# A change to a kernel

A Trainium2 kernel in raw Bass. Each change is traced through the code before it is run; then its result is given, and at the end why.

## The inputs

From the reference program:

~~~python
kernel_name = 'mk_audio_tower_d1_tok_audfeat512_r4_ba0586'
~~~

The reference program's inputs, by name, type and shape:

~~~text
x: float32 [16, 8008, 1]
L0_tok_W: float32 [128, 64]
L0_tok_pos_embed: float32 [1, 250, 128]
L0_attn_A: float32 [2, 128, 16]
L0_attn_D_skip: float32 [2, 128]
L0_attn_WB: float32 [2, 128, 16]
L0_attn_bB: float32 [2, 16]
L0_attn_WC: float32 [2, 128, 16]
L0_attn_bC: float32 [2, 16]
L0_attn_Wdt: float32 [2, 128, 128]
L0_attn_bdt: float32 [2, 128]
L0_attn_Wlin: float32 [2, 128, 128]
L0_attn_blin: float32 [2, 128]
L0_attn_Wdec: float32 [128, 128]
L0_attn_bdec: float32 [128]
L0_ffn_Wr: float32 [128, 8]
L0_ffn_br: float32 [8]
L0_ffn_W1: float32 [8, 128, 512]
L0_ffn_b1: float32 [8, 512]
L0_ffn_W2: float32 [8, 512, 128]
L0_ffn_b2: float32 [8, 128]
~~~

## The kernel

This version passes the check below. Parts that the changes do not touch are left out, as marked.

~~~python
import numpy as np
import concourse.bass as bass
from concourse import mybir
from contextlib import ExitStack
SEQS, LENGTH, CHANNELS, STATES, LAYERS = 16, 249, 128, 16, 2
PATCH, STRIDE = 64, 32
EXPERTS, HIDDEN, TOP = 8, 512, 2
PER_TILE = 2
TOK = PER_TILE * LENGTH
TILES = SEQS // PER_TILE
TOKENS = SEQS * LENGTH
SLOTS = TILES * LAYERS
GROUPS = CHANNELS // (128 // STATES)
GCH = CHANNELS // GROUPS
BANK = 512
CHUNK = 125
CHUNKS = 4
CHUNK_TOK = [125, 125, 125, TOK - 3 * CHUNK]
FCH = HIDDEN // 128
EPS = 1e-5
CAP = -(-TOKENS // 128) * 128 + 128
BLOCKS = (TOKENS * TOP) // 128 + EXPERTS
SPARE = EXPERTS * CAP
FEWEST = -(-TOKENS * TOP // 128)
QUEUE_ROWS = SPARE + (BLOCKS - FEWEST) * 128
ROW = CHANNELS + 1
RESULT = TILES * CHUNKS * CHUNK
NOWHERE = 1 << 20
UP, DOWN = HIDDEN + FCH, HIDDEN + CHANNELS
def audio_tower(nc, x_rows, w_tok, pos, a_cols, w_dt, w_b, w_c, w_lin, w_dec, vecs, w_r, b_r, w_up, w_down,
                spread, gather, eye, before, small, places, out):
    f32, f32r, bf16, i32 = mybir.dt.float32, mybir.dt.float32r, mybir.dt.bfloat16, mybir.dt.int32
    queue = nc.dram_tensor("queue", (QUEUE_ROWS, ROW), f32, kind="Internal").ap()
    results = nc.dram_tensor("results", (TOP * RESULT, CHANNELS), f32, kind="Internal").ap()
    ALU, ACT, AX = mybir.AluOpType, mybir.ActivationFunctionType, mybir.AxisListType
    with ExitStack() as ctx:
        def sb(name, shape, dt=f32):
            return ctx.enter_context(nc.sbuf_tensor(name, shape, dt))
        def sem(name):
            return ctx.enter_context(nc.semaphore(name))
        rows = sb("rows", [PATCH, SEQS, LENGTH])
        wtok = sb("wtok", [PATCH, CHANNELS])
# ... lines 43 to 51 left out
        NV = 14
        vec = sb("vec", [128, NV])
        bdt, bbr, bcr, dsk, bln = (lambda l, k=k: vec[:, 2 * k + l:2 * k + l + 1] for k in range(5))
        bdec, epsc, zero, one = (vec[:, 10 + k:11 + k] for k in range(4))
        spread_in = sb("spread_in", [128, 8, 128])
        spreadr = sb("spreadr", [128, 8, 128], f32r)
        gath = sb("gath", [128, 4, 32])
        mean_w = sb("mean_w", [128, 128])
# ... lines 60 to 67 stand in the diff
        sml = sb("sml", [128, 6 * EXPERTS])
        first_of = sml[:, 0:8]
        region = sml[:, 8:16]
        valid = sml[0:CHUNK, 16:20]
        number = sml[:, 20:21]
        spare = sml[:, 21:22]
        expert = sml[:, 24:32]
        plc = sb("plc", [CHUNK, TOP, CHUNKS])
        hT = sb("hT", [128, TILES * TOK])
        Y = [sb(f"Y{l}", [128, TOK]) for l in range(LAYERS)]
        B = [sb(f"B{p}", [128, TOK]) for p in range(2)]
        C = [sb(f"C{p}", [128, TOK]) for p in range(2)]
        S_dt = [sb(f"S_dt{p}", [128, 2, TOK], f32r) for p in range(2)]
        S_dx = [sb(f"S_dx{p}", [128, 2, TOK], f32r) for p in range(2)]
        decay = [sb(f"decay{k}", [128, PER_TILE, LENGTH]) for k in range(4)]
        state = [sb(f"state{k}", [128, TOK]) for k in range(4)]
        hc_all = sb("hc_all", [128, 8 * TOK])
        hc = [hc_all[:, k * TOK:(k + 1) * TOK] for k in range(8)]
        cen_w = sb("cen_w", [128, 128])
        dskip = sb("dskip", [128, LAYERS, 128])
        act_y = sb("act_y", [128, TOK])
        lin1 = sb("lin1", [128, TOK])
        zpre = sb("zpre", [128, TOK])
        zexp = sb("zexp", [128, TOK])
        dt = sb("dt", [128, TOK])
        dx = sb("dx", [128, TOK])
        dt_hi, dt_lo, dx_hi, dx_lo = (sb(n, [128, TOK], f32r) for n in ("dt_hi", "dt_lo", "dx_hi", "dx_lo"))
        cen = sb("cen", [128, TOK])
        sq = sb("sq", [128, TOK])
        rstd = sb("rstd", [128, TOK])
        h_s = sb("h_s", [128, CHUNKS * CHUNK])
        rcen = sb("rcen", [128, TOK])
        rsq = sb("rsq", [128, TOK])
        rrstd = sb("rrstd", [128, TOK])
        xn = sb("xn", [128, CHUNKS * CHUNK])
        E3 = [CHUNK, CHUNKS, EXPERTS]
        prob = sb("prob", E3)
        small_k = sb("small_k", [CHUNK, CHUNKS])
        top = sb("top", [CHUNK, TOP, CHUNKS])
        key = sb("key", [CHUNK, CHUNKS])
        same = sb("same", E3)
        hot = [sb(f"hot{j}", E3) for j in range(TOP)]
        left = sb("left", E3)
        taken = sb("taken", E3, bf16)
        fill = sb("fill", [128, EXPERTS])
        seat = sb("seat", E3)
        pick = sb("pick", E3)
        seat_f = sb("seat_f", [CHUNK, TOP, CHUNKS])
        seats = sb("seats", [CHUNK, TOP, CHUNKS], i32)
        staged = sb("staged", [CHUNK, TOP, CHUNKS, ROW])
        gates = sb("gates", [CHUNK, TILES, TOP, CHUNKS])
        htok = sb("htok", [CHUNK, TILES, CHUNKS * CHANNELS])
        padding = sb("padding", [128, ROW])
        ends = sb("ends", [128, EXPERTS], i32)
        tab8 = [sb(f"tab8{k}", [128, EXPERTS]) for k in range(5)]
# ... lines 123 to 129 stand in the diff
        xT = [sb(f"xT{b}", [128, 128]) for b in range(2)]
        ysb = [sb(f"ysb{b}", [128, CHANNELS]) for b in range(2)]
        def lay(store, at, n, parts=128):
            return [store[0:parts, at + b * n:at + (b + 1) * n] for b in range(2)]
# ... lines 134 to 141 stand in the diff
        def up_out(b, f):
            at = (2 * b + f // 2) * BANK + 128 * (f % 2)
            return psum[:, at:at + 128]
        DT, DX, NSUM, POST, PRE = 0, 2, 5, 6, 7
        param_in, tok_in, moe_in = sem("param_in"), sem("tok_in"), sem("moe_in")
        consts = sem("consts")
        rep_dt, rep_dx = sem("rep_dt"), sem("rep_dx")
        exp_done, b_done, scan_done = sem("exp_done"), sem("b_done"), sem("scan_done")
        hc_done, nsum_done = sem("hc_done"), sem("nsum_done")
        diag_done, abs_done, zexp_done, zlog_done = (sem(n) for n in ("diag_done", "abs_done", "zexp_done", "zlog_done"))
        relu_done, lin_done, linb_done = sem("relu_done"), sem("lin_done"), sem("linb_done")
        dec_done, resid_done = sem("dec_done"), sem("resid_done")
        tok_done, h_done, cenm_done, cen_done = sem("tok_done"), sem("h_done"), sem("cenm_done"), sem("cen_done")
        sq_done, var_done, ln_done, rstd_done, y0_done = (sem(n) for n in ("sq_done", "var_done", "ln_done", "rstd_done", "y0_done"))
        wdt_done, z_done, dt_done, dx_done = (sem(n) for n in ("wdt_done", "z_done", "dt_done", "dx_done"))
        hi_done, dtlo_done, dxlo_done, s_in = sem("hi_done"), sem("dtlo_done"), sem("dxlo_done"), sem("s_in")
        wb_done, b_ready, wc_done, c_ready = (sem(n) for n in ("wb_done", "b_ready", "wc_done", "c_ready"))
        (r_cenm, r_cen, r_sq, r_var, r_ln, r_rstd, r_xn, r_logit, r_shift, r_pexp, r_step, r_mask, r_prefix, r_seats,
         r_trh, r_htok, r_trx, r_staged, r_places) = (sem("r_" + n) for n in (
             "cenm", "cen", "sq", "var", "ln", "rstd", "xn", "logit", "shift", "pexp", "step", "mask", "prefix", "seats",
             "trh", "htok", "trx", "staged", "places"))
# ... lines 163 to 176 stand in the diff
                slot(2 * t - 1, layer=0, after=(t - 2, 1), project=(2 * t, 1, 2 * t - 2), late=False, embed=t + 1 if a else None,
                     route=(t - 2, None, t - 3 if b else None))
                if c:
                    slot(2 * t, layer=1, after=(t, 0), project=(2 * t + 1, 0, t + 2), late=False, embed=None,
                         route=(None, t - 2, t - 3 if b else None))
            slot(0, layer=0, after=None, project=(1, 0, 2), late=True, embed=1)
            slot(1, layer=0, after=(0, 0), project=(2, 1, 1), late=True, embed=2)
            slot(2, layer=1, after=(1, 0), project=(3, 0, 3), late=False, embed=None)
            pair(2, True, False, True)
            with engine.Fori(3, TILES - 1) as t:
# ... lines 187 to 193 left out
        def parity_of(h, layer):
            return h % 2 if isinstance(h, int) else 1 - layer
# ... lines 196 to 199 left out
        def tile_of(tensor, t):
            return tensor[:, bass.ds(t * TOK, TOK)]
        def early(x, n):
            return isinstance(x, int) and x < n
# ... lines 204 to 218 left out
        def _(sp):
            for dst, src in ((wtok[:], w_tok), (wdt[:], w_dt), (wb16[:], w_b), (wc16[:], w_c), (vec[:], vecs),
                             (acol[:], a_cols), (pos2[:, 0, :], pos), (pos2[:, 1, :], pos), (spread_in[:], spread),
                             (gath[:], gather), (wlin[:], w_lin), (wdec[:], w_dec), (ident[:], eye), (before_in[:], before),
                             (wr[:], w_r), (brr[:], b_r), (sml[:], small), (plc[:, 0, :], places[:, 0, :]), (plc[:, 1, :], places[:, 1, :])):
                sp.dma_start(dst, src).then_inc(param_in, 16)
            sp.dma_start(up_all[:], w_up).then_inc(moe_in, 16)
            sp.dma_start(down_all[:], w_down).then_inc(moe_in, 16)
            sp.wait_ge(pad_set, 2)
            for k in range(BLOCKS - FEWEST):
                sp.dma_start(queue[SPARE + 128 * k:SPARE + 128 * k + 128, :], padding[:]).then_inc(spare_in, 16)
            for k in range(TOK, CHUNKS * CHUNK):
                none = results.rearrange("(a r) d -> a r d", r=CHUNKS * CHUNK)[:, k, :]
                sp.dma_start(none, padding[0:TOP * TILES, 0:CHANNELS]).then_inc(spare_in, 16)
            def place_split(x, par):
                first_hi, second_hi, lo_x = ((2 * x + 1, 2 * x + 2, x + 1) if isinstance(x, int) else
                                             (sp.snap(2 * x + 1), sp.snap(2 * x + 2), sp.snap(x + 1)))
                for n, (S, hi, lo, lo_done) in enumerate(((S_dt, dt_hi, dt_lo, dtlo_done), (S_dx, dx_hi, dx_lo, dxlo_done))):
                    sp.wait_ge(hi_done, (first_hi, second_hi)[n])
                    sp.dma_start(S[par][0:64, 0, :].bitcast(f32), hi[0:64, :].bitcast(f32)).then_inc(s_in, 16)
                    sp.dma_start(S[par][64:128, 1, :].bitcast(f32), hi[64:128, :].bitcast(f32)).then_inc(s_in, 16)
                    sp.wait_ge(lo_done, lo_x)
                    sp.dma_start(S[par][64:128, 0, :].bitcast(f32), lo[0:64, :].bitcast(f32)).then_inc(s_in, 16)
                    sp.dma_start(S[par][0:64, 1, :].bitcast(f32), lo[64:128, :].bitcast(f32)).then_inc(s_in, 16)
# ... lines 243 to 245 left out
                    place_split(project[0], 1 - parity_of(h, layer))
            run_slots(sp, slot)
            sp.wait_ge(pad_set, 3)
            for e in range(EXPERTS):
                end = sp.value_load(ends[0:1, e:e + 1], min_val=0, max_val=SPARE - 128)
                sp.dma_start(queue[bass.ds(end, 128), :], padding[:]).then_inc(padded, 16)
            sp.wait_ge(scattered, 16 * TILES * CHUNKS * TOP)
            sp.wait_ge(padded, 16 * EXPERTS)
# ... lines 254 to 286 stand in the diff
            pool.dma_start(rows[STRIDE:PATCH, :, :], x_rows[:, :, 1:LENGTH + 1]).then_inc(tok_in, 16)
            def low_dt(x):
                pool.wait_ge(hi_done, 2 * x + 1)
                if not early(x, 1):
                    pool.wait_ge(s_in, 128 * x)
                nc.gpsimd.tensor_tensor(dt_lo[:], dt[:], dt_hi[:].bitcast(f32), ALU.subtract).then_inc(dtlo_done, 1)
            low_dt(0)
            def scatter(t, j, k):
                if j == 0 and k == 0:
# ... lines 296 to 298 left out
                    if not isinstance(t, int):
                        nc.gpsimd.tensor_tensor(held[:], ident[0:1, 0:1], ident[0:1, 0:1], ALU.mult)
                n = CHUNK_TOK[k]
                nc.gpsimd.indirect_dma_start(out=queue, out_offset=bass.IndirectOffsetOnAxis(ap=seats[0:n, j, k:k + 1], axis=0),
                                             in_=staged[0:n, j, k, :], in_offset=None).then_inc(scattered, 16)
            def slot(h, layer, after, project, late, embed, route=(None, None, None)):
# ... lines 305 to 307 left out
                for i in range(GROUPS):
                    pool.wait_ge(scan_done, 16 * h + i + 1)
                    if not (early(h, 1) and i < 8):
# ... lines 311 to 314 left out
                    if route[2] is not None and i in at["scatters"]:
                        scatter(route[2], scatter_half(h, layer), at["scatters"].index(i))
            run_slots(pool, slot)
            for k in range(CHUNKS):
                scatter(TILES - 3, 1, k)
            for t in (TILES - 2, TILES - 1):
                for j in range(TOP):
                    for k in range(CHUNKS):
                        scatter(t, j, k)
            def store_rows(b, m, n, before_):
                if before_ is not None:
                    pool.wait_ge(stored[b], before_)
                pool.wait_ge(goes_ready, n)
                nc.gpsimd.tensor_copy(goes_now[b][:], goes[:, bass.ds(m, 1)]).then_inc(goes_set, 1)
                pool.wait_ge(goes_set, n)
                pool.wait_ge(y_ready, n)
                if not isinstance(m, int):
                    nc.gpsimd.tensor_tensor(held[:], ident[0:1, 0:1], ident[0:1, 0:1], ALU.mult)
                nc.gpsimd.indirect_dma_start(out=results, out_offset=bass.IndirectOffsetOnAxis(ap=goes_now[b][:], axis=0),
                                             in_=ysb[b][:], in_offset=None, bounds_check=TOP * RESULT - 1,
                                             oob_is_err=False).then_inc(stored[b], 16)
            for b in range(2):
                store_rows(b, b, b + 1, None)
            with pool.Fori(1, BLOCKS // 2) as j:
                turns, nth = [pool.snap(2 * j), pool.snap(2 * j + 1), pool.snap(2 * j + 2)], pool.snap(16 * j)
                for b in range(2):
                    store_rows(b, turns[b], turns[b + 1], nth)
        @block.scalar
        def _(act):
            nc.scalar.preload_act_table_set("natural_log_exp_and_others")
            act.wait_ge(param_in, 16 * PARAM_DMAS)
            def z_rows(x, layer):
                act.wait_ge(wdt_done, x + 1)
                if not early(x, 1):
                    act.wait_ge(dt_done, x)
                nc.scalar.activation(zpre[:], bank(PRE), ACT.Identity, bias=bdt(layer)).then_inc(z_done, 1)
# ... lines 351 to 359 left out
            def b_rows(x, par, layer):
                act.wait_ge(wb_done, x + 1)
                if not early(x, 2):
                    act.wait_ge(b_done, 16 * (x - 1))
                nc.scalar.activation(B[par][:], bank(PRE), ACT.Identity, bias=bbr(layer)).then_inc(b_ready, 1)
            def c_rows(x, par, layer):
                act.wait_ge(wc_done, x + 1)
                if not early(x, 2):
                    act.wait_ge(hc_done, 16 * (x - 1))
                nc.scalar.activation(C[par][:], bank(PRE), ACT.Identity, bias=bcr(layer)).then_inc(c_ready, 1)
            def high_dt(x):
                act.wait_ge(dt_done, x + 1)
                if not early(x, 1):
                    act.wait_ge(s_in, 128 * x)
                if not early(x, 2):
                    act.wait_ge(exp_done, 16 * (x - 1))
                    act.wait_ge(b_done, 16 * (x - 1))
                nc.scalar.copy(dt_hi[:], dt[:]).then_inc(hi_done, 1)
            def high_dx(x):
                act.wait_ge(dx_done, x + 1)
                nc.scalar.copy(dx_hi[:], dx[:]).then_inc(hi_done, 1)
            def h_rows(t):
                act.wait_ge(tok_done, t + 1)
                nc.scalar.copy(tile_of(hT, t), bank(PRE)).then_inc(h_done, 1)
            def centred(t):
                act.wait_ge(cenm_done, t + 1)
                if not early(t, 1):
                    act.wait_ge(y0_done, t)
                nc.scalar.copy(cen[:], bank(PRE)).then_inc(cen_done, 1)
# ... lines 389 to 391 left out
            def log_variance(t):
                act.wait_ge(var_done, t + 1)
                nc.scalar.activation(rstd[:], bank(PRE), ACT.Ln, bias=epsc).then_inc(ln_done, 1)
# ... lines 395 to 397 left out
            def relu(h):
                act.wait_ge(nsum_done, 4 * h + 4)
                nc.scalar.activation(act_y[:], bank(NSUM), ACT.Relu).then_inc(relu_done, 1)
            def lin_bias(h, layer):
                act.wait_ge(lin_done, h + 1)
                nc.scalar.activation((Y[1], lin1)[layer][:], bank(POST), ACT.Identity, bias=bln(layer)).then_inc(linb_done, 1)
            def residual(t):
                act.wait_ge(dec_done, t + 1)
                if not early(t, 1):
                    act.wait_ge(r_trh, t)
                nc.scalar.activation(h_s[:, 0:TOK], bank(POST), ACT.Identity, bias=bdec).then_inc(resid_done, 1)
            def route_centred(t, k=POST):
                act.wait_ge(r_cenm, t + 1)
                if not early(t, 1):
                    act.wait_ge(r_xn, t)
                nc.scalar.copy(rcen[:], bank(k)).then_inc(r_cen, 1)
# ... lines 414 to 416 left out
            def route_log(t, k=POST):
                act.wait_ge(r_var, t + 1)
                nc.scalar.activation(rrstd[:], bank(k), ACT.Ln, bias=epsc).then_inc(r_ln, 1)
# ... lines 420 to 425 left out
            def route_htok(t):
                act.wait_ge(r_trh, t + 1)
                nc.scalar.copy(htok[:, bass.ds(t, 1), :].rearrange("p t n -> p (t n)"), bank(PRE, 512, CHUNK)).then_inc(r_htok, 1)
            def route_staged(t):
                act.wait_ge(r_trx, t + 1)
                if not early(t, 1):
                    act.wait_ge(scattered, 128 * t)
                for j in range(TOP):
                    nc.scalar.copy(staged[:, j, :, 0:CHANNELS],
                                   bank(PRE, 512, CHUNK).rearrange("p (k d) -> p k d", k=CHUNKS)).then_inc(r_staged, 1)
# ... lines 436 to 450 left out
            def slot(h, layer, after, project, late, embed, route=(None, None, None)):
                at = place(late)
                par = parity_of(h, layer)
                for i in range(GROUPS):
                    act.wait_ge(rep_dt, 16 * h + i + 1)
                    if not (early(h, 1) and i < 4):
                        act.wait_ge(scan_done, 16 * h + i - 3)
                    nc.scalar.activation(decay[i % 4][:, :, 1:LENGTH],
                                         bank(DT + i % 2).rearrange("p (b t) -> p b t", b=PER_TILE)[:, :, 1:LENGTH],
# ... lines 460 to 468 left out
                    if route[0] is not None:
# ... lines 470 to 473 left out
                    if route[1] is not None:
# ... lines 475 to 484 left out
                    if embed is not None:
# ... lines 486 to 527 left out
            route_htok(TILES - 1)
            route_staged(TILES - 1)
            def copy_x(b, n, first=False):
                act.wait_ge(turned, n)
                nc.scalar.copy(xT[b][:], bank(6 + b, 128)).then_inc(xT_ready, 1)
            def relus(b, n):
                act.wait_ge(up_done, n)
                for f in (0, 1):
# ... lines 536 to 561 stand in the diff
            for k in range(4):
                nc.vector.memset(decay[k][:, :, 0:1], 0.0).then_inc(consts, 1)
            nc.vector.memset(padding[:, 0:CHANNELS], 0.0).then_inc(pad_set, 1)
            nc.vector.memset(padding[:, CHANNELS:ROW].bitcast(i32), NOWHERE).then_inc(pad_set, 1)
            nc.vector.memset(h_s[:, TOK:CHUNKS * CHUNK], 0.0).then_inc(consts, 1)
            nc.vector.memset(xn[:, TOK:CHUNKS * CHUNK], 0.0).then_inc(consts, 1)
            nc.vector.memset(onesb[:], 1.0).then_inc(consts, 1)
            dve.wait_ge(param_in, 16 * PARAM_DMAS)
            nc.vector.tensor_copy(beforeb[:], before_in[:]).then_inc(consts, 1)
            nc.vector.tensor_copy(fill[:], region).then_inc(consts, 1)
            nc.vector.tensor_scalar(cen_w[:], ident[:], 1.0 / CHANNELS, None, ALU.subtract).then_inc(consts, 1)
            nc.vector.tensor_copy(spreadr[:], spread_in[:]).then_inc(consts, 1)
            for l in range(LAYERS):
                nc.vector.tensor_scalar(dskip[:, l, :], ident[:], dsk(l), None, ALU.mult).then_inc(consts, 1)
# ... lines 576 to 578 left out
            def normal(t, h):
                dve.wait_ge(rstd_done, t + 1)
                if h is not None:
                    dve.wait_ge(diag_done, h + 1)
                nc.vector.tensor_tensor(Y[0][:], cen[:], rstd[:], ALU.mult).then_inc(y0_done, 1)
            def step(x):
                dve.wait_ge(zlog_done, x + 1)
                if not early(x, 1):
# ... lines 587 to 592 left out
            def low_dx(x):
                dve.wait_ge(hi_done, 2 * x + 2)
                if not early(x, 1):
# ... lines 596 to 609 left out
            def route_norm(t):
                dve.wait_ge(r_rstd, t + 1)
                if not early(t, 1):
                    dve.wait_ge(r_trx, t)
                nc.vector.tensor_tensor(xn[:, 0:TOK], rcen[:], rrstd[:], ALU.mult).then_inc(r_xn, 1)
            def route_shift(t, k=POST):
                link = linker(t, 0)
                dve.wait_ge(r_logit, t + 1)
                lg = bank(k, CHUNKS * EXPERTS, CHUNK).rearrange("p (k e) -> p k e", k=CHUNKS)
# ... lines 619 to 640 left out
            def route_mask(t):
                link = linker(t, 16)
                nc.vector.tensor_copy(gates[:, bass.ds(t, 1), :, :].rearrange("p t j k -> p (t j k)"),
                                      top[:].rearrange("p j k -> p (j k)"))
                link(nc.vector.tensor_tensor(same[:], hot[0][:], hot[1][:], ALU.add))
                if not early(t, 1):
                    dve.wait_ge(r_prefix, t)
                nc.vector.tensor_tensor(taken[:], same[:], over_experts(valid), ALU.mult).then_inc(r_mask, 1)
            def route_seats(t, k=POST):
                link = linker(t, 17)
                dve.wait_ge(r_prefix, t + 1)
                rank = bank(k, CHUNKS * EXPERTS, CHUNK).rearrange("p (k e) -> p k e", k=CHUNKS)
                link(nc.vector.tensor_tensor(seat[:], rank, over_chunks(fill[0:CHUNK, :]), ALU.add))
                total = psum[:, k * BANK + 64:k * BANK + 64 + EXPERTS]
                nc.vector.tensor_tensor(fill[:], fill[:], total, ALU.add)
                if not early(t, 1):
                    dve.wait_ge(scattered, 128 * t)
                for j in range(TOP):
# ... lines 659 to 661 left out
                for j in range(TOP):
                    ins = nc.vector.tensor_reduce(seat_f[:, j, :], (pick, same)[j][:], AX.X, ALU.add)
                nc.vector.tensor_copy(staged[:, :, :, CHANNELS:ROW].bitcast(i32), plc[:].unsqueeze(3)).then_inc(r_places, 1)
# ... lines 665 to 668 left out
                nc.vector.tensor_scalar(plc[:], plc[:], float(CHUNKS * CHUNK), None, ALU.add).then_inc(r_moved, 1)
# ... lines 670 to 673 left out
            def slot(h, layer, after, project, late, embed, route=(None, None, None)):
                at = place(late)
                par = parity_of(h, layer)
                def drive(i):
                    dve.wait_ge(rep_dx, 16 * h + i + 1)
                    nc.vector.tensor_tensor(bank(DX + i % 3), bank(DX + i % 3), B[par][:], ALU.mult).then_inc(b_done, 1)
                dve.wait_ge(b_ready, h + 1)
                drive(0)
                for i in range(GROUPS):
# ... lines 683 to 686 left out
                    if not (early(h, 1) and i < 4):
                        dve.wait_ge(hc_done, 16 * h + i - 3)
                    nc.vector.tensor_tensor_scan(state[i % 4][:], decay[i % 4][:].rearrange("p b t -> p (b t)"),
                                                 bank(DX + i % 3), 0.0, ALU.mult, ALU.add).then_inc(scan_done, 1)
                    if embed is not None and i == at["normal"]:
# ... lines 692 to 700 left out
                    if route[1] is not None:
# ... lines 702 to 730 left out
            link(nc.vector.tensor_tensor(tmp, tmp, here, ALU.mult))
            link(nc.vector.tensor_reduce(tab[:, 0:1], tmp, AX.X, ALU.add))
            link(nc.vector.tensor_scalar(tab[:, 2:3], upto[:, 7:8], number, None, ALU.is_le))
            link(nc.vector.tensor_tensor(tab[:, 2:3], tab[:, 2:3], spare, ALU.mult))
            link(nc.vector.tensor_tensor(tab[:, 0:1], tab[:, 0:1], tab[:, 2:3], ALU.add))
            link(nc.vector.tensor_tensor(tmp, here, expert, ALU.mult))
            nc.vector.tensor_reduce(tab[:, 1:2], tmp, AX.X, ALU.add).then_inc(t_cols, 1)
            dve.wait_ge(t_rows, 1)
# ... lines 739 to 751 stand in the diff
                    ins = nc.vector.tensor_scalar(hid[b][:, f, :], up_out(b, f),
                                                  up_w[b][:, HIDDEN + f:HIDDEN + f + 1], 0.0, ALU.add, ALU.max)
                ins.then_inc(relu_v, 1)
            def finish(b, n, before_):
                dve.wait_ge(down_done, n)
                if before_ is not None:
                    dve.wait_ge(stored[b], 16 * before_)
                nc.vector.tensor_tensor(ysb[b][:], bank(4 + b, 128), down_w[b][:, HIDDEN:DOWN],
# ... lines 760 to 816 stand in the diff
            pe.wait_ge(consts, CONSTS)
            pe.wait_ge(tok_in, 32)
            def tokens(t, prepared):
                if prepared is not None:
                    pe.wait_ge(c_ready, prepared)
                nc.tensor.matmul(bank(PRE), wtok[:], rows[:].rearrange("p b t -> p (b t)")[:, bass.ds(t * TOK, TOK)],
                                 start=True, stop=False)
                nc.tensor.matmul(bank(PRE), ident[:], pos2[:].rearrange("p b t -> p (b t)"), start=False,
                                 stop=True).then_inc(tok_done, 1)
            def centre(t):
                pe.wait_ge(h_done, t + 1)
                nc.tensor.matmul(bank(PRE), cen_w[:], tile_of(hT, t), start=True, stop=True).then_inc(cenm_done, 1)
            def variance(t):
                pe.wait_ge(sq_done, t + 1)
                nc.tensor.matmul(bank(PRE), mean_w[:], sq[:], start=True, stop=True).then_inc(var_done, 1)
            def project_dt(x, layer, ready, embed=None, staged_tiles=None):
                if staged_tiles is not None and not early(staged_tiles, 1):
# ... lines 834 to 838 left out
                if not early(x, 1):
                    pe.wait_ge(c_ready, x)
                if embed is not None:
                    pe.wait_ge(ln_done, embed + 1)
                nc.tensor.matmul(bank(PRE), wdt[:, layer, :], Y[layer][:], start=True, stop=True).then_inc(wdt_done, 1)
            def project_b(x, layer):
                pe.wait_ge(z_done, x + 1)
                nc.tensor.matmul(bank(PRE), wb[:, layer, :, :].rearrange("p n j -> p (n j)"), Y[layer][:],
                                 start=True, stop=True).then_inc(wb_done, 1)
            def project_c(x, layer):
                pe.wait_ge(b_ready, x + 1)
                nc.tensor.matmul(bank(PRE), wc[:, layer, :, :].rearrange("p n j -> p (n j)"), Y[layer][:],
                                 start=True, stop=True).then_inc(wc_done, 1)
            def linear(h, layer, route=(None, None)):
                pe.wait_ge(relu_done, h + 1)
                if route[1] is not None:
                    pe.wait_ge(r_shift, route[1] + 1)
                if route[0] is not None and not early(route[0], 1):
                    pe.wait_ge(r_seats, route[0])
                nc.tensor.matmul(bank(POST), wlin[:, layer, :], act_y[:], start=True, stop=True).then_inc(lin_done, 1)
            def decode(h, t):
                pe.wait_ge(linb_done, h + 1)
                nc.tensor.matmul(bank(POST), wdec[:], lin1[:], start=True, stop=False)
                nc.tensor.matmul(bank(POST), ident[:], tile_of(hT, t), start=False, stop=True).then_inc(dec_done, 1)
            def skip_term(h, layer):
                if not early(h, 1):
                    pe.wait_ge(relu_done, h)
                for quad in range(4):
                    ins = nc.tensor.matmul(psum[32 * quad:32 * quad + 32, NSUM * BANK:NSUM * BANK + TOK],
                                           dskip[:, layer, 32 * quad:32 * quad + 32], Y[layer][:], start=True, stop=False)
                ins.then_inc(diag_done, 1)
            def sum_states(h, k):
                pe.wait_ge(hc_done, 16 * h + 4 * k + 4)
                for i in range(4 * k, 4 * k + 4):
                    quad = group(i) // 4
                    ins = nc.tensor.matmul(psum[32 * quad:32 * quad + 32, NSUM * BANK:NSUM * BANK + TOK],
                                           gath[:, group(i) % 4, :], hc[i % 8][:], start=False, stop=(k == 3))
                ins.then_inc(nsum_done, 1)
            def route_centre(t):
                pe.wait_ge(resid_done, t + 1)
                nc.tensor.matmul(bank(POST), cen_w[:], h_s[:, 0:TOK], start=True, stop=True).then_inc(r_cenm, 1)
            def route_variance(t):
                pe.wait_ge(r_sq, t + 1)
                nc.tensor.matmul(bank(POST), mean_w[:], rsq[:], start=True, stop=True).then_inc(r_var, 1)
            def route_logits(t):
                pe.wait_ge(r_xn, t + 1)
                for k in range(CHUNKS):
                    ins = nc.tensor.matmul(psum[0:CHUNK, POST * BANK + EXPERTS * k:POST * BANK + EXPERTS * (k + 1)],
                                           xn[:, CHUNK * k:CHUNK * (k + 1)], wr[:], start=True, stop=True)
                ins.then_inc(r_logit, 1)
            def route_turn_h(t, prepared=None):
                if prepared is not None:
                    pe.wait_ge(c_ready, prepared)
                for k in range(CHUNKS):
                    ins = nc.tensor.transpose(psum[0:CHUNK, PRE * BANK + 128 * k:PRE * BANK + 128 * (k + 1)],
                                              h_s[:, CHUNK * k:CHUNK * (k + 1)], ident[:])
                ins.then_inc(r_trh, 1)
            def route_turn_x(t):
                pe.wait_ge(r_xn, t + 1)
                pe.wait_ge(r_htok, t + 1)
                for k in range(CHUNKS):
                    ins = nc.tensor.transpose(psum[0:CHUNK, PRE * BANK + 128 * k:PRE * BANK + 128 * (k + 1)],
                                              xn[:, CHUNK * k:CHUNK * (k + 1)], ident[:])
                ins.then_inc(r_trx, 1)
            def route_prefix(t, h=None):
                pe.wait_ge(r_mask, t + 1)
                if h is not None:
                    pe.wait_ge(linb_done, h)
                at0 = POST * BANK
                for k in range(CHUNKS):
                    dst = psum[0:CHUNK, at0 + EXPERTS * k:at0 + EXPERTS * (k + 1)]
# ... lines 910 to 912 left out
                for q in range(CHUNKS):
                    ins = nc.tensor.matmul(psum[:, at0 + 64:at0 + 64 + EXPERTS], onesb[:], taken[:, q, :], start=(q == 0),
                                           stop=(q == CHUNKS - 1))
# ... lines 916 to 922 left out
            def slot(h, layer, after, project, late, embed, route=(None, None, None)):
# ... lines 924 to 926 left out
                for i in range(GROUPS):
                    g = group(i)
                    if not (early(h, 1) and i < 2):
                        pe.wait_ge(exp_done, 16 * h + i - 1)
                    nc.tensor.matmul(bank(DT + i % 2), spreadr[:, g % 8, :], S_dt[par][:, g // 8, :], start=True,
                                     stop=True).then_inc(rep_dt, 1)
                    if not (early(h, 1) and i < 3):
                        pe.wait_ge(scan_done, 16 * h + (i - 2 if i >= 3 else (0, -2, -1)[i]))
                    nc.tensor.matmul(bank(DX + i % 3), spreadr[:, g % 8, :], S_dx[par][:, g // 8, :], start=True,
# ... lines 936 to 948 left out
                    if route[0] is not None and i == at["r_cenm"]:
                        route_centre(route[0])
                    if route[1] is not None:
                        for name, job in (("r_var", route_variance), ("r_logit", route_logits), ("r_trh", route_turn_h),
                                          ("r_trx", route_turn_x), ("r_prefix", route_prefix)):
                            if i == at[name]:
                                if job is route_turn_h:
                                    job(route[1], h + 1 if late else h + 2)
                                elif job is route_prefix:
# ... lines 958 to 960 left out
                    if embed is not None:
# ... lines 962 to 967 left out
                    if project:
                        x, l, ready = project
                        if i == at["wdt"]:
                            project_dt(x, l, ready, embed if late else None,
                                       route[1] + 1 if late and route[1] is not None else route[0])
# ... lines 973 to 987 left out
            route_variance(TILES - 1)
            route_logits(TILES - 1)
            pe.wait_ge(r_staged, 2 * TILES - 2)
            route_turn_h(TILES - 1)
            route_turn_x(TILES - 1)
            route_prefix(TILES - 1)
            pe.wait_ge(t_cols, 1)
            for c in range(2):
# ... lines 996 to 1004 stand in the diff
                for f in range(FCH):
                    ins = nc.tensor.matmul(up_out(b, f),
                                           up_w[b][:, 128 * f:128 * (f + 1)], xT[b][:], start=True, stop=True)
                ins.then_inc(up_done, 1)
            def down(b, m):
                pe.wait_ge(relu_a, m + 1)
                pe.wait_ge(relu_v, m + 1)
                pe.wait_ge(down_copied, m + 1)
                for f in range(FCH):
                    ins = nc.tensor.matmul(bank(4 + b, 128), hid[b][:, f, :],
                                           down_w[b][:, 128 * f:128 * (f + 1)], start=(f == 0), stop=(f == FCH - 1))
                ins.then_inc(down_done, 1)
# ... lines 1017 to 1032 stand in the diff
    import concourse.bacc as bacc
    from concourse.bass_utils import run_bass_kernel_spmd
    g = {k: np.asarray(v) for k, v in inputs.items()}
    c = np.ascontiguousarray
    at = lambda n: g["L0_attn_" + n]
    fn = lambda n: g["L0_ffn_" + n]
    samples = (LENGTH + 1) * STRIDE
    cols = [at("bdt").T, np.repeat(at("bB"), GCH, axis=1).T, np.repeat(at("bC"), GCH, axis=1).T, at("D_skip").T, at("blin").T,
# ... lines 1041 to 1048 left out
    before = np.triu(np.ones((CHUNK, CHUNK), np.float32), 1)
    small = np.zeros((128, 6 * EXPERTS), np.float32)
    small[:, 0:8] = EXPERTS - np.arange(EXPERTS)
    small[:, 8:16] = CAP * np.arange(EXPERTS)
    small[:, 16:20] = p[:, None] < np.array(CHUNK_TOK)
    small[:, 20] = p
    small[:, 21] = SPARE + 128 * np.maximum(p - FEWEST, 0)
    small[:, 24:32] = np.arange(EXPERTS)
    places = (RESULT * np.arange(TOP)[:, None] + CHUNK * np.arange(CHUNKS)[None, :])[None] + p[:CHUNK, None, None]
    arrays = {
# ... lines 1059 to 1065 left out
        "w_r": fn("Wr"), "b_r": np.broadcast_to(fn("br"), (128, EXPERTS)),
        "w_up": np.concatenate([fn("W1").transpose(1, 0, 2), fn("b1").reshape(EXPERTS, FCH, 128).transpose(2, 0, 1)], axis=2),
        "w_down": np.concatenate([fn("W2").reshape(EXPERTS, FCH, 128, 128).transpose(2, 0, 1, 3).reshape(128, EXPERTS, HIDDEN),
                                  np.broadcast_to(fn("b2"), (128, EXPERTS, CHANNELS))], axis=2),
# ... lines 1070 to 1075 left out
    out = nc.dram_tensor("out", (TOKENS, CHANNELS), mybir.dt.float32, kind="ExternalOutput").ap()
    audio_tower(nc, *args, out)
    r = run_bass_kernel_spmd(nc, [arrays], core_ids=[0])
    return r.results[0]["out"].reshape(SEQS, LENGTH, CHANNELS)
~~~

## The check

Each version is built for the chip and then run in the instruction-level simulator with its race detector on. The run must end, and the outputs must be finite and agree with the reference within bounds. A version can fail by a data race, a semaphore race, a deadlock, NaN or inf, wrong values, a read of memory that it has not written, or a refusal by the build. The simulator fills memory that was never written with NaN and refuses most reads of bytes that still belong to an earlier tile. The race detector takes semaphore waits and drains, with what follows from them, as order. Queue order serves between TensorE's matmuls and transposes, except in the row-tile case below; on another engine it does not order a compute instruction's write after an earlier compute instruction's read, whatever the distance. It also counts as data races, when nothing orders them, two engines on one PSUM bank and 32-partition quadrant, reads included; two matmuls from different row tiles of one tiling mode into one bank and quadrant; and two Pool instructions in which different Q7 cores both read or both write the same 16 partitions, the cores being counted from each operand's start partition. A wait on an engine's compute instruction covers its earlier compute instructions. Most reads of SBUF or PSUM bytes last written under another tensor's name are refused, padding included.

## Change 1, to the kernel above

~~~diff
--- before.py
+++ after.py
@@ -60,8 +60,9 @@
         ident = sb("ident", [128, 128])
         wr = sb("wr", [128, EXPERTS])
         brr = sb("brr", [128, EXPERTS])
-        up_all = sb("up_all", [128, EXPERTS, UP])
-        down_all = sb("down_all", [128, EXPERTS, DOWN])
+        moe_all = sb("moe_all", [128, EXPERTS * (UP + DOWN)])
+        up_all = moe_all[:, 0:EXPERTS * UP].rearrange("p (e n) -> p e n", e=EXPERTS)
+        down_all = moe_all[:, EXPERTS * UP:].rearrange("p (e n) -> p e n", e=EXPERTS)
         before_in = sb("before_in", [CHUNK, CHUNK])
         beforeb = sb("beforeb", [CHUNK, CHUNK], bf16)
         onesb = sb("onesb", [CHUNK, 128], bf16)
@@ -123,7 +124,7 @@
         blocks_i = sb("blocks_i", [128, EXPERTS], i32)
         tab = sb("tab", [128, 3])
         table = sb("table", [1, 2, BLOCKS], i32)
-        xg = [sb(f"xg{b}", [128, ROW]) for b in range(2)]
+        xg = [sb(f"xg{b}", [128, ROW]) for b in range(4)]
         goes = sb("goes", [128, BLOCKS], i32)
         held = sb("held", [1, 1])
         goes_now = [sb(f"goes_now{b}", [128, 1], i32) for b in range(2)]
@@ -134,8 +135,7 @@
         up_w = lay(hc_all, 0, UP)
         down_w = lay(hc_all, 2 * UP, DOWN)
         hid = [v.rearrange("p (f m) -> p f m", f=FCH) for v in lay(hc_all, 2 * (UP + DOWN), FCH * 128)]
-        yb = [v.rearrange("p (j k d) -> p j k d", j=TOP, k=CHUNKS) for v in lay(hT, 0, TOP * CHUNKS * CHANNELS, CHUNK)]
-        acc = [v.rearrange("p (k d) -> p k d", k=CHUNKS) for v in lay(hT, 2 * TOP * CHUNKS * CHANNELS, CHUNKS * CHANNELS, CHUNK)]
+        yb = moe_all[0:CHUNK, 0:TILES * TOP * CHUNKS * CHANNELS].rearrange("p (t j k d) -> p t j k d", t=TILES, j=TOP, k=CHUNKS)
         psum = ctx.enter_context(nc.psum_tensor("psum", [128, 8 * BANK], f32))
         def bank(k, n=TOK, p=128):
             return psum[0:p, k * BANK:k * BANK + n]
@@ -163,14 +163,14 @@
         r_pick, r_sum, r_moved = (sem("r_" + n) for n in ("pick", "sum", "moved"))
         scattered, spare_in, pad_set, padded = (sem(n) for n in ("scattered", "spare_in", "pad_set", "padded"))
         t_step, t_cols, t_rows, t_ready = (sem(n) for n in ("t_step", "t_cols", "t_rows", "t_ready"))
-        xg_in = [sem(f"xg_in{b}") for b in range(2)]
+        xg_in = [sem(f"xg_in{b}") for b in range(4)]
         goes_set = sem("goes_set")
         turned, xT_ready, goes_ready, up_copied, down_copied = (sem(n) for n in ("turned", "xT_ready", "goes_ready", "up_copied", "down_copied"))
         up_done, relu_a, relu_v, down_done, y_ready = (sem(n) for n in ("up_done", "relu_a", "relu_v", "down_done", "y_ready"))
         stored = [sem(f"stored{b}") for b in range(2)]
-        yb_in = [sem(f"yb_in{b}") for b in range(2)]
+        yb_in = sem("yb_in")
         half_sum, summed = sem("half_sum"), sem("summed")
-        out_done = [sem(f"out_done{b}") for b in range(2)]
+        out_done = sem("out_done")
         block = ctx.enter_context(nc.Block())
         def run_slots(engine, slot):
             def pair(t, a, b, c):
@@ -254,33 +254,29 @@
             sp.wait_ge(spare_in, 16 * (BLOCKS - FEWEST + CHUNKS * CHUNK - TOK))
             sp.wait_ge(t_ready, 1)
             def load(m, b, free):
+                if isinstance(m, int):
+                    row = sp.value_load(table[0:1, 0, m:m + 1], min_val=0, max_val=QUEUE_ROWS - 128)
+                else:
+                    row = sp.value_load(table[0:1, 0, bass.ds(m, 1)], min_val=0, max_val=QUEUE_ROWS - 128)
                 if free is not None:
-                    row = sp.value_load(table[0:1, 0, bass.ds(m, 1)], min_val=0, max_val=QUEUE_ROWS - 128)
                     sp.wait_ge(turned, free)
                     sp.wait_ge(goes_ready, free)
-                else:
-                    row = sp.value_load(table[0:1, 0, m:m + 1], min_val=0, max_val=QUEUE_ROWS - 128)
                 sp.dma_start(xg[b][:], queue[bass.ds(row, 128), :]).then_inc(xg_in[b], 16)
-            load(0, 0, None)
-            load(1, 1, None)
-            with sp.Fori(1, BLOCKS // 2) as j:
-                free = [sp.snap(2 * j - 1), sp.snap(2 * j)]
-                for b in range(2):
-                    load(2 * j + b, b, free[b])
-            def fetch(t, b):
+            for m in range(4):
+                load(m, m, None)
+            with sp.Fori(1, BLOCKS // 4) as j:
+                free = [sp.snap(4 * j - 3 + b) for b in range(4)]
+                for b in range(4):
+                    load(4 * j + b, b, free[b])
+            for m in range(BLOCKS - 2, BLOCKS):
+                load(m, m % 4, m - 3)
+            for b in range(2):
+                sp.wait_ge(stored[b], 16 * (BLOCKS // 2))
+            with sp.Fori(0, TILES) as t:
                 tile = results.rearrange("(j t r) d -> t j r d", j=TOP, t=TILES)
                 for j in range(TOP):
                     src = tile[bass.ds(t, 1), j, :, :].rearrange("a (k p) d -> p (a k) d", k=CHUNKS)
-                    sp.dma_start(yb[b][:, j, :, :], src).then_inc(yb_in[b], 16)
-            for b in range(2):
-                sp.wait_ge(stored[b], 16 * (BLOCKS // 2))
-            for b in range(2):
-                fetch(b, b)
-            with sp.Fori(1, TILES // 2) as j:
-                tiles, before_ = [sp.snap(2 * j), sp.snap(2 * j + 1)], [sp.snap(2 * j - 1), sp.snap(2 * j)]
-                for b in range(2):
-                    sp.wait_ge(summed, before_[b])
-                    fetch(tiles[b], b)
+                    sp.dma_start(yb[:, bass.ds(t, 1), j, :, :].rearrange("p t k d -> p (t k) d"), src).then_inc(yb_in, 16)
         @block.gpsimd
         def _(pool):
             pool.dma_start(rows[0:STRIDE, :, :], x_rows[:, :, 0:LENGTH]).then_inc(tok_in, 16)
@@ -536,26 +532,39 @@
                     ins = nc.scalar.activation(hid[b][:, f, :], up_out(b, f), ACT.Relu,
                                                bias=up_w[b][:, HIDDEN + f:HIDDEN + f + 1])
                 ins.then_inc(relu_a, 1)
+            def copy_up(m, b):
+                e = act.value_load(table[0:1, 1, m:m + 1] if isinstance(m, int) else table[0:1, 1, bass.ds(m, 1)],
+                                   min_val=0, max_val=EXPERTS - 1)
+                if not early(m, 2):
+                    act.wait_ge(relu_a, m - 1)
+                    act.wait_ge(relu_v, m - 1)
+                nc.scalar.copy(up_w[b][:], up_all[:, bass.ds(e, 1), :].rearrange("p e n -> p (e n)")).then_inc(up_copied, 1)
+            act.wait_ge(moe_in, 32)
+            act.wait_ge(t_ready, 1)
+            copy_up(0, 0)
             copy_x(0, 1)
+            copy_up(1, 1)
+            relus(0, 1)
+            copy_x(1, 2)
             def turn(m, b):
+                copy_up(m + 1, 1 - b)
                 relus(b, m + 1)
                 copy_x(1 - b, m + 2)
-            with act.Fori(0, BLOCKS // 2 - 1) as j:
+            turn(1, 1)
+            with act.Fori(1, BLOCKS // 2 - 1) as j:
                 turn(2 * j, 0)
                 turn(2 * j + 1, 1)
             turn(BLOCKS - 2, 0)
             relus(1, BLOCKS)
-            with act.Fori(0, TILES // 2) as j:
-                tiles, nth = [act.snap(2 * j), act.snap(2 * j + 1)], [act.snap(2 * j + 1), act.snap(2 * j + 2)]
-                for b in range(2):
-                    act.wait_ge(summed, nth[b])
-                    tile = out.rearrange("(t r) d -> t r d", t=TILES)[bass.ds(tiles[b], 1), :, :]
-                    act.dma_start(tile[:, 0:3 * CHUNK, :].rearrange("a (k p) d -> p (a k) d", k=3),
-                                  acc[b][:, 0:3, :]).then_inc(out_done[b], 16)
-                    act.dma_start(tile[:, 3 * CHUNK:TOK, :].rearrange("a p d -> p (a d)"),
-                                  acc[b][0:CHUNK_TOK[3], 3, :]).then_inc(out_done[b], 16)
-            for b in range(2):
-                act.wait_ge(out_done[b], 16 * 2 * (TILES // 2))
+            with act.Fori(0, TILES) as t:
+                nth = act.snap(t + 1)
+                act.wait_ge(summed, nth)
+                tile = out.rearrange("(t r) d -> t r d", t=TILES)[bass.ds(t, 1), :, :]
+                act.dma_start(tile[:, 0:3 * CHUNK, :].rearrange("a (k p) d -> p (a k) d", k=3),
+                              yb[:, bass.ds(t, 1), 0, 0:3, :].rearrange("p t k d -> p (t k) d")).then_inc(out_done, 16)
+                act.dma_start(tile[:, 3 * CHUNK:TOK, :].rearrange("a p d -> p (a d)"),
+                              yb[0:CHUNK_TOK[3], bass.ds(t, 1), 0, 3, :].rearrange("p t d -> p (t d)")).then_inc(out_done, 16)
+            act.wait_ge(out_done, 16 * 2 * TILES)
         @block.vector
         def _(dve):
             nc.vector.memset(mean_w[:], 1.0 / CHANNELS).then_inc(consts, 1)
@@ -739,13 +748,11 @@
             nc.vector.tensor_copy(table[:].rearrange("a c m -> a (c m)"), bank(4, 2 * BLOCKS, 1)).then_inc(t_ready, 1)
             dve.wait_ge(moe_in, 32)
             dve.wait_ge(t_ready, 1)
-            def copy_up(e, b, n):
-                nc.vector.tensor_copy(up_w[b][:], up_all[:, bass.ds(e, 1), :].rearrange("p e n -> p (e n)")).then_inc(up_copied, 1)
             def copy_down(e, b):
                 nc.vector.tensor_copy(down_w[b][:], down_all[:, bass.ds(e, 1), :].rearrange("p e n -> p (e n)")).then_inc(down_copied, 1)
-            def copy_goes(m, b, nth):
-                dve.wait_ge(xg_in[b], 16 * nth)
-                nc.vector.tensor_copy(goes[:, bass.ds(m, 1)], xg[b][:, CHANNELS:ROW].bitcast(i32)).then_inc(goes_ready, 1)
+            def copy_goes(m, q, nth):
+                dve.wait_ge(xg_in[q], 16 * nth)
+                nc.vector.tensor_copy(goes[:, bass.ds(m, 1)], xg[q][:, CHANNELS:ROW].bitcast(i32)).then_inc(goes_ready, 1)
             def relus(b, n):
                 dve.wait_ge(up_done, n)
                 for f in (2, 3):
@@ -760,57 +767,43 @@
                                         ALU.add).then_inc(y_ready, 1)
             def expert_of(m):
                 return dve.value_load(table[0:1, 1, bass.ds(m, 1)], min_val=0, max_val=EXPERTS - 1)
-            def turn(m, b, nth, done_before, is_last=False):
-                o = 1 - b
-                if not is_last:
-                    e = expert_of(m + 1)
-                    if not early(m, 1):
-                        dve.wait_ge(relu_a, m)
-                        dve.wait_ge(relu_v, m)
-                    copy_up(e, o, None)
+            def turn(m, q, nth, done_before, is_last=False):
+                b, o = q % 2, 1 - q % 2
                 relus(b, m + 1)
                 if done_before is not None:
                     finish(o, m, None if early(done_before, 1) else done_before)
                 if not is_last:
-                    copy_goes(m + 1, o, nth)
+                    e = expert_of(m + 1)
+                    copy_goes(m + 1, (q + 1) % 4, nth)
                     if not early(m, 1):
                         dve.wait_ge(y_ready, m)
                     copy_down(e, o)
-            e = expert_of(0)
-            copy_up(e, 0, None)
-            copy_down(e, 0)
+            copy_down(expert_of(0), 0)
             copy_goes(0, 0, 1)
-            half = BLOCKS // 2
             turn(0, 0, 1, None)
-            turn(1, 1, 2, 0)
-            turn(2, 0, 2, 0)
-            turn(3, 1, 3, 1)
-            with dve.Fori(2, half - 1) as j:
-                turn(2 * j, 0, j + 1, j - 1)
-                turn(2 * j + 1, 1, j + 2, j)
-            turn(BLOCKS - 2, 0, half, half - 2)
-            turn(BLOCKS - 1, 1, None, half - 1, is_last=True)
-            finish(1, BLOCKS, half - 1)
-            def combine(t, b, fetched, free, nth):
-                dve.wait_ge(yb_in[b], fetched)
-                if free is not None:
-                    dve.wait_ge(out_done[b], free)
+            turn(1, 1, 1, 0)
+            turn(2, 2, 1, 0)
+            turn(3, 3, 2, 1)
+            with dve.Fori(1, BLOCKS // 4) as j:
+                for q in range(4):
+                    turn(4 * j + q, q, j + 1 if q < 3 else j + 2, 2 * j + (-1, 0, 0, 1)[q])
+            turn(BLOCKS - 2, 0, BLOCKS // 4 + 1, BLOCKS // 2 - 2)
+            turn(BLOCKS - 1, 1, None, BLOCKS // 2 - 1, is_last=True)
+            finish(1, BLOCKS, BLOCKS // 2 - 1)
+            with dve.Fori(0, TILES) as t:
+                dve.wait_ge(yb_in, 32 * t + 32)
                 for choice in range(TOP):
                     if choice:
-                        dve.wait_ge(half_sum, nth)
+                        dve.wait_ge(half_sum, t + 1)
                     for k in range(CHUNKS):
-                        before_ = acc[b][:, k, :] if choice else \
+                        first = yb[:, bass.ds(t, 1), 0, k, :].rearrange("p t d -> p (t d)")
+                        before_ = first if choice else \
                             htok[:, bass.ds(t, 1), CHANNELS * k:CHANNELS * (k + 1)].rearrange("p t d -> p (t d)")
                         ins = nc.vector.scalar_tensor_tensor(
-                            out=acc[b][:, k, :], in0=yb[b][:, choice, k, :],
+                            out=first, in0=yb[:, bass.ds(t, 1), choice, k, :].rearrange("p t d -> p (t d)"),
                             scalar=gates[:, bass.ds(t, 1), choice, k:k + 1].rearrange("p t k -> p (t k)"),
                             in1=before_, op0=ALU.mult, op1=ALU.add)
                     ins.then_inc(summed if choice else half_sum, 1)
-            for b in range(2):
-                combine(b, b, 32, None, b + 1)
-            with dve.Fori(1, TILES // 2) as j:
-                for b in range(2):
-                    combine(2 * j + b, b, 32 * j + 32, 32 * j, 2 * j + b + 1)
         @block.tensor
         def _(pe):
             pe.wait_ge(param_in, 16 * PARAM_DMAS)
@@ -996,9 +989,9 @@
                 ins = nc.tensor.matmul(psum[0:1, 4 * BANK + c * BLOCKS:4 * BANK + (c + 1) * BLOCKS], tab[0:BLOCKS, c:c + 1],
                                        ident[0:BLOCKS, 0:BLOCKS], start=True, stop=True)
             ins.then_inc(t_rows, 1)
-            def turn_x(b, nth, m):
-                pe.wait_ge(xg_in[b], 16 * nth)
-                nc.tensor.transpose(bank(6 + b, 128), xg[b][:, 0:CHANNELS], ident[:]).then_inc(turned, 1)
+            def turn_x(q, nth, m):
+                pe.wait_ge(xg_in[q], 16 * nth)
+                nc.tensor.transpose(bank(6 + q % 2, 128), xg[q][:, 0:CHANNELS], ident[:]).then_inc(turned, 1)
             def up(b, m):
                 pe.wait_ge(xT_ready, m + 1)
                 pe.wait_ge(up_copied, m + 1)
@@ -1017,16 +1010,18 @@
             turn_x(0, 1, 0)
             up(0, 0)
             turn_x(1, 1, 1)
-            def turn(m, b, nth):
-                up(b, m)
+            def turn(m, q, nth):
+                up(q % 2, m)
                 if nth is not None:
-                    turn_x(1 - b, nth, m + 1)
-                down(1 - b, m - 1)
-            turn(1, 1, 2)
-            with pe.Fori(1, BLOCKS // 2 - 1) as j:
-                turn(2 * j, 0, j + 1)
-                turn(2 * j + 1, 1, j + 2)
-            turn(BLOCKS - 2, 0, BLOCKS // 2)
+                    turn_x((q + 1) % 4, nth, m + 1)
+                down(1 - q % 2, m - 1)
+            turn(1, 1, 1)
+            turn(2, 2, 1)
+            turn(3, 3, 2)
+            with pe.Fori(1, BLOCKS // 4) as j:
+                for q in range(4):
+                    turn(4 * j + q, q, j + 1 if q < 3 else j + 2)
+            turn(BLOCKS - 2, 0, BLOCKS // 4 + 1)
             turn(BLOCKS - 1, 1, None)
             down(1, BLOCKS - 1)
 def kernel(**inputs):
~~~

### Trace

1. The hunks, in order.
 - `up_all`/`down_all` become views of `moe_all` [128, 9248].
 - `xg` and `xg_in` go from 2 to 4. `yb` leaves `hT` for `moe_all`, and `acc` goes.
 - `yb_in` and `out_done` go from one per buffer to one each.
 - SP: loads four ahead; fetches all tiles in one loop without a `summed` wait.
 - ACT: takes `copy_up` from DVE; stores from `yb`.
 - DVE: `turn` by four slots; sums in place in `yb`.
 - PE: `turn_x` by four slots.

2. Constants: TOKENS = 3984, BLOCKS = 62 + 8 = 70, BLOCKS//2 = 35, BLOCKS//4 = 17, UP = 516, DOWN = 640. `moe_all` has 8·1156 = 9248 floats. `yb` takes 8·2·4·128 = 8192 of them, so it lies inside. The two views total what the two tensors did.

3. Space: `xg` grows by 2·516 = 1032 bytes.
 - The printed tensors come to 205,226 bytes per partition. Lines 43 to 51 are left out. They hold `wdt`, `wb16`, `wc16`, `wb`, `wc`, `acol`, `pos2`, `wlin` and `wdec`, which by their uses come to about 6,984.
 - That makes about 212,210 against the roughly 208 KiB (212,992) that the Trainium skill's SBUF page calls usable.
 - It fits by some 780 bytes without padding. Rounding each tensor to 32 bytes would add about 1,160 and overflow. No rounding by this allocator is shown, so a refusal stays possible and unproved.

4. SP loads. Does slot reuse wait for its readers?
 - Blocks 0..3 load freely. For j = 1, blocks 4..7 wait `turned` and `goes_ready` at 1..4, so block m waits m−3, which covers block m−4 in the same slot.
 - j = 16 loads 64..67. The tail loads 68 and 69 into slots 0 and 1 with 65 and 66.
 - `sp.wait_ge(turned, free)` and `sp.wait_ge(goes_ready, free)` cover the PE and DVE readers. One load per `xg_in[b]` is in flight at a time.

5. PE counts.
 - `turn(1, 1, 1)` turns block 2 at slot 2, count 1. `turn(3, 3, 2)` turns block 4 at slot 0, count 2.
 - In the loop at j = 16, q = 3 turns block 68 at count 18, and slot 0 has 17 + 1 = 18 loads. `turn(BLOCKS - 2, 0, BLOCKS // 4 + 1)` turns block 69 at slot 1, count 18.
 - Bank 6 + q%2 for block m+1 was last read for block m−1. `up` first waits `xT_ready` at m+1, which covers that read.

6. ACT `copy_up`. For m = 2 it waits `relu_a` and `relu_v` at 1, and the last, m = 69, waits 68, so block m−2 has finished with `up_w[b]`.
 - Both relu engines first waited `up_done`, so the matmul reads are over too.
 - Was `hc_all` free for ACT's first write? `act.wait_ge(t_ready, 1)` follows `t_rows`, a PE increment later than every `sum_states`, and TensorE matmuls complete in order. `moe_in` 32 is waited as well.
 - The ACT bias read of `up_w` follows `up_done`, which PE reached only after `up_copied`.

7. Deadlock? ACT in turn m needs `relu_v` at m, from DVE's turn m−1, which needs `up_done` m. PE's `up(m-1)` needs `up_copied` m and `xT_ready` m, both issued earlier on ACT. PE's `down(m-1)` needs `down_copied` m, from DVE's previous turn. SP needs only blocks four back. Every edge points backwards.

8. DVE counts.
 - `finish` of block m−1 needs (m−1)//2 earlier stores: m = 3 gives 1; in the loop 2j−1, 2j, 2j, 2j+1; m = 68 gives 33, m = 69 gives 34, and the final finish gives 34. All equal the arguments.
 - `copy_goes` counts agree with step 5. The `y_ready` wait before `copy_down` stays.

9. `yb` over the weights. SP waits `stored[b]` at 16·35 for both buffers. The last stores follow `y_ready`, hence `down_done`, hence `up_copied` and `down_copied` at 70. The readers of `moe_all` are finished before the first fetch.

10. The fetch loop. SP issues, for t = 0..7 and j = 0, 1, `sp.dma_start(yb[...], src).then_inc(yb_in, 16)`, with no wait inside the loop. Sixteen DMAs can be in flight on one semaphore, whose total is 256.
 - DVE waits `dve.wait_ge(yb_in, 32 * t + 32)`: 32 at t = 0, 128 at t = 3, 256 at t = 7.
 - Which increments can make 32 at t = 0? Those of tile 0, but also those of tile 1, or one of each.
 - Does issue on one SP queue order them? The Trainium skill's DMA page says completion is not FIFO per issuing engine, and that a wait on a semaphore shared by DMAs in flight can pass before the earlier one has landed; it asks for one semaphore per in-flight slot.
 - The 32 can be met while tile 0's second half is still landing.

11. Does another line close that? The removed code had `yb_in[b]` per buffer and `sp.wait_ge(summed, before_[b])` before reuse, so at most the two DMAs counted together were in flight per semaphore. Both are gone. Nothing between the wait and `scalar_tensor_tensor` re-orders the data. Only the final wait, at 256, takes every increment; the first seven are ambiguous. The finding is a wait that different increments can meet, with an unordered read of `yb` behind it.

12. The rest of the tail. `half_sum` is raised and waited by DVE at t+1, so the in-place second sum is ordered after the first. The output reads and writes the same elements. ACT stores after `summed` t+1. `out_done` is waited once at its full 256, so sharing it does no harm. Chunk 3 of a tile reads rows that SP had zero-filled.

13. Weighing. The pipeline of four slots and the move of `copy_up` hold. The shared `yb_in` is ambiguous on every schedule, since its DMAs are issued unordered by construction. A space refusal would come earlier but rests on unseen rounding. The forecast is a semaphore race on `yb_in`, with a data race on `yb` as its companion.

Verdict before the run: it fails with a semaphore race (chance of passing: 13 in 100).

### Result

The version was refused by the build.

~~~text
AssertionError: ran out of SBUF while allocating tensor ysb0 (dt.float32[128, 128]); need 512B, have 480B (base=228864, top=229344)
  line 1072, in kernel: audio_tower(nc, *args, out)
  line 132, in audio_tower: ysb = [sb(f"ysb{b}", [128, CHANNELS]) for b in range(2)]
  line 38, in sb: return ctx.enter_context(nc.sbuf_tensor(name, shape, dt))
~~~

## Trying a fix

The build stops at `ysb0`: it needs 512 bytes per partition, and 480 remain between base 228864 and top 229344. `ysb1` needs another 512, so the two together lack 544. The change set this off with `xg = [sb(f"xg{b}", [128, ROW]) for b in range(4)]`: two more buffers of 516 bytes, 1,088 if rounded to 32. `moe_all` merely equals the two tensors it replaced. A repair must find 544 bytes and keep four slots. The change emptied `hT` of `yb` and `acc`, so `ysb` can be two views of it, first written by `finish`, after DVE waited `t_rows`; PE raises that after its last `decode`. Steps 10 and 11 hold a second fault, on `yb_in`, mended too: one semaphore per tile, so that each 32 takes every increment.

~~~diff
--- before.py
+++ after.py
@@ -130,5 +130,5 @@
         goes_now = [sb(f"goes_now{b}", [128, 1], i32) for b in range(2)]
         xT = [sb(f"xT{b}", [128, 128]) for b in range(2)]
-        ysb = [sb(f"ysb{b}", [128, CHANNELS]) for b in range(2)]
+        ysb = [hT[:, b * CHANNELS:(b + 1) * CHANNELS] for b in range(2)]
         def lay(store, at, n, parts=128):
             return [store[0:parts, at + b * n:at + (b + 1) * n] for b in range(2)]
@@ -169,5 +169,5 @@
         up_done, relu_a, relu_v, down_done, y_ready = (sem(n) for n in ("up_done", "relu_a", "relu_v", "down_done", "y_ready"))
         stored = [sem(f"stored{b}") for b in range(2)]
-        yb_in = sem("yb_in")
+        yb_in = [sem(f"yb_in{t}") for t in range(TILES)]
         half_sum, summed = sem("half_sum"), sem("summed")
         out_done = sem("out_done")
@@ -273,9 +273,9 @@
             for b in range(2):
                 sp.wait_ge(stored[b], 16 * (BLOCKS // 2))
-            with sp.Fori(0, TILES) as t:
+            for t in range(TILES):
                 tile = results.rearrange("(j t r) d -> t j r d", j=TOP, t=TILES)
                 for j in range(TOP):
                     src = tile[bass.ds(t, 1), j, :, :].rearrange("a (k p) d -> p (a k) d", k=CHUNKS)
-                    sp.dma_start(yb[:, bass.ds(t, 1), j, :, :].rearrange("p t k d -> p (t k) d"), src).then_inc(yb_in, 16)
+                    sp.dma_start(yb[:, bass.ds(t, 1), j, :, :].rearrange("p t k d -> p (t k) d"), src).then_inc(yb_in[t], 16)
         @block.gpsimd
         def _(pool):
@@ -791,6 +791,6 @@
             turn(BLOCKS - 1, 1, None, BLOCKS // 2 - 1, is_last=True)
             finish(1, BLOCKS, BLOCKS // 2 - 1)
-            with dve.Fori(0, TILES) as t:
-                dve.wait_ge(yb_in, 32 * t + 32)
+            for t in range(TILES):
+                dve.wait_ge(yb_in[t], 16 * TOP)
                 for choice in range(TOP):
                     if choice:
~~~

Without the two `ysb` tensors the last allocation is gone and 480 bytes stay free. `ysb` covers the first 256 of the 3,984 columns of `hT`, whose printed readers are PE matmuls finished before `t_rows`. Each tile semaphore gets two DMAs and is waited at their full 32. Seven more semaphores should fit. The remaining risk is a left-out late user of `hT`, a register shortage in the four-slot loops, or a count that the refusal hid. Chance of passing: 80 in 100.

The patched version passed the check.

The run confirms that the space now suffices and that no race or wrong value shows; the patched version was not run on a chip. The patch cures the refusal for the check and keeps four `xg` slots and every fetch in flight. It gives up the rolled tile loops on SP and DVE and takes seven more semaphores. The `yb_in` hunks were not tested alone, so the run does not prove that they were needed.

## Why change 1 failed

The rule that decides the case comes from the message: every tensor must end at or below the top. It is arithmetic alone, before any order of events counts. In the starting kernel, with only two `xg` buffers, the set ended 544 bytes below the top if each tensor is rounded to 32 bytes, which is likely. That margin protected its `ysb` line.

On a chip. The build refuses this version, so no program exists and nothing reaches a chip.

The trace in hindsight. Step 3 met the cause and let it go: "It fits by some 780 bytes without padding." It set aside its own remark that rounding "would add about 1,160 and overflow". With that rounding and its 6,984 for the unprinted tensors the sum is about 213,370. The message implies 213,504 if 16 KiB is reserved below, which fits closely but is an inference. A margin smaller than the computed rounding should have moved the forecast to the build refusal. Base 228,864, a multiple of 32, agrees with rounding.

Step 13 ranked the `yb_in` race first although it knew that a refusal would come earlier. That second fault remains a finding by reading: no run reached it with the shared semaphore. The increments of a later tile are ordered neither after the wait for 32 nor after the increments which that wait is meant to count. The patched version does not have it, since each `yb_in[t]` receives two DMAs and is waited at their full count.

To carry over. When a change adds buffers to a nearly full SBUF, add the space up with each tensor rounded to 32 bytes, and treat a margin of the unrounded sum that is smaller than the rounding as a likely refusal, ranked before any race.
